# A change to a kernel

A Trainium2 kernel in raw Bass. Each change is traced through the code before it is run; then its result is given, and at the end why.

## The inputs

From the reference program:

~~~python
kernel_name = 'mk_adaln_ffn_d1_seqx_r8_26a2a9'
~~~

The reference program's inputs, by name, type and shape:

~~~text
x: float32 [32, 32, 256]
itok_B_0_7: int32 [32]
L0_cond_Wg: float32 [256, 1024]
L0_cond_Wu: float32 [256, 1024]
L0_cond_Wd: float32 [1024, 256]
L0_cond_Ag: float32 [8, 256, 16]
L0_cond_Bg: float32 [8, 16, 1024]
L0_cond_Au: float32 [8, 256, 16]
L0_cond_Bu: float32 [8, 16, 1024]
L0_cond_Ad: float32 [8, 1024, 16]
L0_cond_Bd: float32 [8, 16, 256]
L0_ffn_ln_w: float32 [256]
L0_ffn_ff_ln_w: float32 [256]
L0_ffn_wq: float32 [256, 2048]
L0_ffn_wk: float32 [256, 512]
L0_ffn_wv: float32 [256, 512]
L0_ffn_wo: float32 [2048, 256]
L0_ffn_wg: float32 [256, 16]
L0_ffn_w1: float32 [16, 256, 256]
L0_ffn_w3: float32 [16, 256, 256]
L0_ffn_w2: float32 [16, 256, 256]
~~~

## The kernel

This version passes the check below. Parts that the changes do not touch are left out, as marked.

~~~python
from contextlib import ExitStack
import numpy as np
import concourse.bass as bass
from concourse import mybir
ALU = mybir.AluOpType
ACT = mybir.ActivationFunctionType
F32 = mybir.dt.float32
F32R = mybir.dt.float32r
I32 = mybir.dt.int32
U32 = mybir.dt.uint32
AX = mybir.AxisListType
P = 128
SEQ = 32
D = 256
KD = D // P
T = 1024
NT = T // P
SPT = P // SEQ
GROUP = 512
# ... lines 20 to 25 stand in the diff
RANK = 16
HEADS, KVH, HD = 32, 8, 64
QPK = HEADS // KVH
KVP = KVH // 2
QKC = (HEADS + KVH) * HD // GROUP
NE, TOPK = 16, 4
EPS = 1e-5
SCALE = 1.0 / 8.0
WG, WU, BG, BU, WD, AD, MCOLS = 0, 256, 512, 640, 768, 1024, 1152
AG, AU, BD, HCOLS = 0, 256, 512, 768
QCHUNKS = (HEADS + 2 * KVH) * HD // GROUP
OCHUNKS = 4
ECOLS = 3 * KD * D
C_COS, C_SIN, C_MASK, C_LN, C_FF, C_EXP, C_EPS, CCOLS = 0, 64, 128, 384, 386, 388, 389, 390
def build(nc, x, seq_adapter, cond_head, cond_w, qkv_w, wo_w, gate_w, expert_w, norms, consts, out):
    with ExitStack() as ctx:
        cursor = [nc.sbuf_base + 31 & ~31]
        def sb(name, shape, dt=F32):
            size = 4 * int(np.prod(shape[1:]))
            t = nc.alloc_sbuf_tensor_at(name, shape, dt, offset=cursor[0])
            cursor[0] += size + 31 & ~31
            assert cursor[0] <= nc.sbuf_usable_end, (name, cursor[0], nc.sbuf_usable_end)
            return t
        def pair(name, shape):
            return sb(name + "_hi", shape, F32R), sb(name + "_lo", shape, F32R)
        def sem(name):
            return ctx.enter_context(nc.semaphore(name))
# ... lines 53 to 58 left out
        seq_ids = sb("seq_ids", [P, NT * SPT], I32)
        part_id = sb("part_id", [P, 1], I32)
        part_f = sb("part_f", [P, 1])
        row_off = sb("row_off", [P, NT * SPT])
        below = sb("below", [P, NT * SPT])
        amask = sb("amask", [P, NT * SPT])
        meansq1 = sb("meansq1", [P, NT])
        shifted1 = sb("shifted1", [P, NT])
        rstd1 = sb("rstd1", [P, NT])
# ... lines 68 to 73 stand in the diff
        overlay = cursor[0]
        x_rows = sb("x_rows", [P, TPG, D])
        head_hi, head_lo = pair("head", [P, HCOLS])
        cw_hi, cw_lo = pair("cw", [P, MH, MCOLS])
# ... lines 78 to 89 left out
        wo_hi, wo_lo = pair("wo", [P, KVP * QPK, D])
        h2T_hi, h2T_lo = pair("h2T", [P, KD, T])
        kT_blk = sb("kT_blk", [P, KVP, SPT, 2, 2, SEQ], F32R)
        v_blk_hi, v_blk_lo = pair("v_blk", [P, KVH, SPT, HD])
# ... lines 94 to 104 left out
        after = cursor[0]
# ... lines 106 to 108 left out
        zmax = sb("zmax", [P, KVH * SPT])
        zsum = sb("zsum", [P, KVH * SPT])
        zinv = sb("zinv", [P, KVP, 2, SPT])
        oT_hi, oT_lo = pair("oT", [P, KVP * QPK, P])
# ... lines 113 to 119 left out
        wtok = sb("wtok", [P, NT, NE])
        wT = sb("wT", [P, P])
        logit = sb("logit", [P, NT, NE])
        top8 = sb("top8", [P, NT, 8])
        topi = sb("topi", [P, NT, 8], U32)
        topi_f = sb("topi_f", [P, NT, TOPK])
        tope = sb("tope", [P, NT, TOPK])
# ... lines 127 to 134 stand in the diff
        mgated = sb("mgated", [P, 2, GROUP])
        mact = sb("mact", [P, 2, GROUP])
        mact_hi, mact_lo = pair("mactp", [P, 2, GROUP])
        assert cursor[0] <= end_of_attention
        w_dram = nc.dram_tensor("moe_weights", (NE, NT, P), F32, kind="Internal").ap()
        ringA = ps("ringA", [P, 2, GROUP])
        ringT = ps("ringT", [P, 2, GROUP])
        wide = ps("wide", [P, 4, GROUP])
        gu = [(ringA[:, 0, :], ringA[:, 1, :]), (ringT[:, 0, :], ringT[:, 1, :])]
# ... lines 144 to 150 left out
        NCH = 1 + MH + QCHUNKS + OCHUNKS + 1
        hi_in = [sem(f"hi_in{i}") for i in range(NCH)]
        lo_done = sem("lo_done")
# ... lines 154 to 163 left out
        c_full = sem("c_full")
# ... lines 165 to 170 left out
        h2T_hi_done, h2T_lo_done = sem("h2T_hi_done"), sem("h2T_lo_done")
        qk_full, qk_read, qk_roped = sem("qk_full"), sem("qk_read"), sem("qk_roped")
        kT_zero, blocks_zero, v_spread = sem("kT_zero"), sem("blocks_zero"), sem("v_spread")
        v_full, v_hi_done, v_lo_done = sem("v_full"), sem("v_hi_done"), sem("v_lo_done")
# ... lines 175 to 178 left out
        o_full, o_normed = sem("o_full"), sem("o_normed")
        oT_full, oT_hi_done, oT_lo_done = sem("oT_full"), sem("oT_hi_done"), sem("oT_lo_done")
        y_full, x1_done = sem("y_full"), sem("x1_done")
# ... lines 182 to 188 stand in the diff
        ew_lo_done = sem("ew_lo_done")
        ew_hi_in = [sem(f"ew_hi_in{i}") for i in range(2)]
        wbc_in = [sem(f"wbc_in{i}") for i in range(2)]
# ... lines 192 to 203 left out
        FIRST_WO = len(chunks)
        per = KVP * QPK // OCHUNKS
        chunks += [(wo_w[:, c * per:(c + 1) * per, :].rearrange("p k n -> p (k n)"),
                    wo_hi[:, c * per:(c + 1) * per, :].rearrange("p k n -> p (k n)"),
                    wo_lo[:, c * per:(c + 1) * per, :].rearrange("p k n -> p (k n)"))
                   for c in range(OCHUNKS)]
        chunks += [(gate_w, wg_hi[:, :, :].rearrange("p k n -> p (k n)"),
                    wg_lo[:, :, :].rearrange("p k n -> p (k n)"))]
        assert len(chunks) == NCH
        def wait(eng, semaphore, value):
            if isinstance(value, int) and value <= 0:
                return
            eng.wait_ge(semaphore, value)
        def xT_bank(g, k):
            return gu[0][k] if g == 0 else wide[:, 3, :]
        def xa_bank(g, i):
            return gu[1][i] if g == 0 else wide[:, 3, :]
# ... lines 221 to 227 stand in the diff
                         ringT[:, c % 2, :].rearrange("p (g s q) -> p g s q", g=QPK, s=SPT))]
            bank = ringT[:, 0, :].rearrange("p (a s k) -> p a s k", a=KVP, s=SPT)
            rows = [slice(j * HD, (j + 1) * HD) for j in range(2)]
            return [(kT_blk[row, :, :, part, j, :], bank[row, :, :, :]) for j, row in enumerate(rows)]
        def o_turned(a, oT):
            return (oT[:, a * QPK:(a + 1) * QPK, :].rearrange("p g (s q) -> p g s q", s=SPT),
                    ringT[:, a % 2, :].rearrange("p (s g q) -> p g s q", s=SPT, g=QPK))
        def lo_part(lo, full, hi):
            return dict(out=lo, in0=full, in1=hi.bitcast(F32), op=ALU.subtract)
        block = ctx.enter_context(nc.Block())
        @block.sync
        def _(sp):
            def raw(n, src, cols):
                wait(sp, lo_done, n - 1)
# ... lines 242 to 253 left out
            def spread_v(t):
                sp.wait_ge(v_lo_done, t + 1)
# ... lines 256 to 260 left out
            sp.wait_ge(blocks_zero, 2)
# ... lines 262 to 276 left out
            with sp.Fori(1, NE // 2) as i:
# ... lines 278 to 290 left out
        def _(pool):
            def load_hi(n):
                pool.dma_start(chunks[n][1], chunks[n][0]).then_inc(hi_in[n], 16)
            for n in range(FIRST_QKV):
# ... lines 295 to 300 stand in the diff
                    pool.wait_ge(ident_zero, 1)
                    pool.affine_select(out=ident[:, :], in_=ident[:, :], compare_op=ALU.not_equal, fill=1.0,
                                       base=0, pattern=[[-1, P]], channel_multiplier=1).then_inc(ident_done, 1)
            def split(n):
# ... lines 305 to 307 left out
                pool.wait_ge(lo_done, n)
                pool.tensor_tensor(**lo_part(lo, staging[:, n % 2, 0:hi.shape[-1]], hi)).then_inc(lo_done, 1)
            for n in range(2, FIRST_WO):
                split(n)
                if n - 2 + FIRST_QKV < FIRST_WO:
                    load_hi(n - 2 + FIRST_QKV)
            load_hi(NCH - 1)
            def row_scales(g):
                cols = slice(g * TPG, (g + 1) * TPG)
                pool.wait_ge(meansq1_done, TPG * (g + 1))
                pool.tensor_scalar(shifted1[:, cols], meansq1[:, cols], EPS, None, ALU.add).then_inc(shifted1_done, 1)
                pool.wait_ge(shifted1_done, g + 1)
                pool.tensor_tensor(rstd1[:, cols], shifted1[:, cols],
                                   cst[:, C_EXP:C_EXP + 1].broadcast_to([P, TPG]), ALU.pow).then_inc(rstd1_done, 1)
# ... lines 322 to 324 left out
            def attention_rows(t):
                wait(pool, kl_full, t)
                pool.tensor_tensor(hrow[:, 1, :], resid[:, t, :], rstd1[:, bass.ds(t, 1)].broadcast_to([P, D]),
                                   ALU.mult).then_inc(h_ready, 1)
            def rope_add(t, c):
# ... lines 330 to 334 left out
                for f in range(2):
                    last = pool.tensor_tensor(rot[:, :, f, :], cos[:, :, f, :], sin[:, :, 1 - f, :], ALU.add)
                last.then_inc(qk_roped, 1)
            def shift(t):
                pool.wait_ge(zmax_done, t + 1)
                zv = z[:, :, :, :].rearrange("p a n k -> p (a n) k")
                pool.tensor_tensor(zv, zv, zmax[:, :].unsqueeze(2).broadcast_to([P, KVH * SPT, SEQ]),
                                   ALU.subtract).then_inc(z_shifted, 1)
            def moe_rows(t):
                pool.wait_ge(meansq2_done, t + 1)
                pool.tensor_tensor(shifted2[:, :], meansq2[:, :], cst[:, C_EPS:C_EPS + 1], ALU.add).then_inc(shifted2_done, 1)
                pool.wait_ge(shifted2_done, t + 1)
                pool.tensor_tensor(rstd2[:, :], shifted2[:, :], cst[:, C_EXP:C_EXP + 1], ALU.pow).then_inc(rstd2_done, 1)
                pool.wait_ge(rstd2_done, t + 1)
                if not (isinstance(t, int) and t == 0):
                    pool.wait_ge(kl_full, t + 4)
                pool.tensor_tensor(hrow[:, 0, :], resid[:, t, :], rstd2[:, 0:1].broadcast_to([P, D]),
                                   ALU.mult).then_inc(h2_ready, 1)
            attention_rows(0)
            attention_rows(1)
            rope_add(0, 0)
# ... lines 356 to 368 stand in the diff
                    attention_rows(t + 2)
                if moe:
                    moe_rows(t - 2)
# ... lines 372 to 375 left out
            attend(0, moe=False)
            for n in range(FIRST_WO, NCH):
                split(n)
            attend(1, moe=False)
            attend(2)
            with pool.Fori(3, NT - 2) as t:
# ... lines 382 to 390 stand in the diff
                               ).then_inc(ew_hi_in[b], 16)
            def expert_lo(e, b, i):
                pool.wait_ge(ew_hi_in[b], 16 * (i + 1))
                pool.wait_ge(ew_raw_in[b], 16 * (i + 1))
                pool.tensor_tensor(**lo_part(ew_lo[:, b, :], ew_raw[:, b, :], ew_hi[:, b, :])).then_inc(ew_lo_done, 1)
# ... lines 396 to 408 stand in the diff
            experts(NE // 2 - 1, last=True)
        @block.scalar
        def _(act_e):
# ... lines 412 to 431 left out
            def rows_out(g):
                act_e.wait_ge(c_full, g + 1)
# ... lines 434 to 439 left out
            def kl_hi(moe, attn):
                if moe is not None:
                    for k in range(KD):
                        last = copy(h2T_hi[:, k, bass.ds(moe * P, P)], kl_bank(moe)[:, k * P:(k + 1) * P],
                                    cst[:, C_FF + k:C_FF + k + 1])
                    last.then_inc(h2T_hi_done, 1)
                if attn is not None:
                    for k in range(KD):
                        last = copy(hT_hi[:, k, :], attn_bank(attn)[:, k * P:(k + 1) * P],
                                    cst[:, C_LN + k:C_LN + k + 1])
                    last.then_inc(hT_hi_done, 1)
            def v_part(t):
                act_e.wait_ge(v_full, t + 1)
                wait(act_e, zsum_done, t)
                wait(act_e, v_spread, 16 * 2 * SPT * t)
                copy(v_hi[:, :], ringA[:, 1, :]).then_inc(v_hi_done, 1)
            def residual_square(t):
                act_e.wait_ge(x1_done, t + 1)
                wait(act_e, shifted2_done, t)
                act_e.wait_ge(meansq1_done, NT) if isinstance(t, int) and t == 0 else wait(act_e, meansq2_done, t)
                act_e.activation(hrow[:, 0, :], resid[:, t, :], ACT.Square, scale=D ** -0.5,
                                 accum_out=meansq2[:, :]).then_inc(meansq2_done, 1)
            def turned_hi(t):
                for c in range(QKC):
                    act_e.wait_ge(qkT_full, QKC * t + c + 1)
                    for dst, src in turned(c, 0, qT_hi):
                        last = copy(dst, src)
                    last.then_inc(qkT_hi_done, 1)
            def outputs_hi(t, a):
                act_e.wait_ge(oT_full, KVP * t + a + 1)
                copy(*o_turned(a, oT_hi)).then_inc(oT_hi_done, 1)
            def attend(t, before=True, attn=True, moe=True, rows=True):
# ... lines 472 to 478 left out
                act_e.activation(zv, zv, ACT.Exp).then_inc(prob_done, 1)
# ... lines 480 to 482 left out
                for j in range(2):
                    act_e.wait_ge(pT_full, 2 * t + j + 1)
                    copy(pT_hi[:, j * 4:(j + 1) * 4, :].rearrange("p a n -> p (a n)"), ringT[:, j, :]).then_inc(pT_hi_done, 1)
# ... lines 486 to 517 left out
            attend(0, before=False, moe=False)
            attend(1, moe=False)
# ... lines 520 to 522 left out
            attend(NT - 2, rows=False)
            attend(NT - 1, attn=False, rows=False)
            residual_square(NT - 2)
            for a in range(KVP):
# ... lines 527 to 538 stand in the diff
                for b in range(2):
                    for s in range(4):
                        step = i * 8 + (4 * b + s)
                        act_e.wait_ge(m_full, step + 1)
                        wait(act_e, m_gated, step - 1)
                        act_e.activation(msilu[:, s % 2, :], gu[1 - s % 2][0], ACT.Silu).then_inc(m_silu, 1)
                        act_e.wait_ge(m_act, step + 1)
                        wait(act_e, m_used, step - 1)
                        copy(mact_hi[:, s % 2, :], mact[:, s % 2, :]).then_inc(m_hi, 1)
            experts(0)
            with act_e.Fori(1, NE // 2) as i:
                experts(i)
        @block.vector
        def _(dve):
            def first_split(n):
# ... lines 554 to 556 left out
                dve.tensor_tensor(**lo_part(lo, staging[:, n, 0:hi.shape[-1]], hi)).then_inc(lo_done, 1)
# ... lines 558 to 567 left out
            dve.tensor_scalar(row_off[:, :], seq_ids[:, :], -float(RANK), part_f[:, 0:1], ALU.mult, ALU.add).then_inc(mask_done, 1)
            dve.wait_ge(mask_done, 2)
            dve.tensor_scalar(below[:, :], row_off[:, :], RANK - 0.5, None, ALU.is_le).then_inc(mask_done, 1)
            dve.wait_ge(mask_done, 3)
# ... lines 572 to 577 stand in the diff
                return dve.tensor_tensor(dst.rearrange("p (s n) -> p s n", n=SEQ), src.rearrange("p (s n) -> p s n", n=SEQ),
                                         picked, ALU.mult)
            def xa_mask(g, i):
                dve.wait_ge(xa_full, 2 * g + i + 1)
# ... lines 582 to 585 left out
            def down_a(g):
                dve.wait_ge(act_used, MH * (g + 1))
                wait(dve, meansq1_done, TPG * g)
                masked(xa[:, 1, :], g, wide[:, 2, :]).then_inc(da_masked, 1)
                dve.wait_ge(da_hi_done, g + 1)
                dve.tensor_tensor(**lo_part(da_lo[:, :], xa[:, 1, :], da_hi[:, :])).then_inc(da_lo_done, 1)
            def hidden(s):
                dve.wait_ge(silu_done, s + 1)
                dve.tensor_tensor(act[:, s % 2, :], silu_g[:, s % 2, :], gu[s % 2][1], ALU.mult).then_inc(act_done, 1)
                dve.wait_ge(act_hi_done, s + 1)
                dve.tensor_tensor(**lo_part(act_lo[:, s % 2, :], act[:, s % 2, :], act_hi[:, s % 2, :])).then_inc(act_lo_done, 1)
            def kl_lo(moe, attn):
                if moe is not None:
                    for k in range(KD):
                        last = dve.scalar_tensor_tensor(
                            out=h2T_lo[:, k, bass.ds(moe * P, P)], in0=kl_bank(moe)[:, k * P:(k + 1) * P],
                            scalar=cst[:, C_FF + k:C_FF + k + 1], in1=h2T_hi[:, k, bass.ds(moe * P, P)].bitcast(F32),
                            op0=ALU.mult, op1=ALU.subtract)
                    last.then_inc(h2T_lo_done, 1)
                if attn is not None:
                    for k in range(KD):
                        last = dve.scalar_tensor_tensor(
                            out=hT_lo[:, k, :], in0=attn_bank(attn)[:, k * P:(k + 1) * P],
                            scalar=cst[:, C_LN + k:C_LN + k + 1], in1=hT_hi[:, k, :].bitcast(F32),
                            op0=ALU.mult, op1=ALU.subtract)
                    last.then_inc(hT_lo_done, 1)
            def rope_products(t, c):
                dve.wait_ge(qk_full, QKC * t + c + 1)
                wait(dve, qk_roped, QKC * t + c - 1)
                heads = GROUP // HD
                src = ringA[:, c % 2, :].rearrange("p (h d) -> p h d", d=HD)
                for dst, col in ((qc, C_COS), (qs, C_SIN)):
# ... lines 618 to 625 stand in the diff
            def residual(t):
                dve.wait_ge(y_full, t + 1)
                dve.tensor_tensor(resid[:, t, :], ringA[:, 0, 0:D], resid[:, t, :], ALU.add).then_inc(x1_done, 1)
            for i in range(2):
# ... lines 630 to 632 left out
            for s in range(MH * NG):
# ... lines 634 to 643 left out
                    dve.wait_ge(hT_hi_done, 1)
                    kl_lo(None, 0)
            rope_products(0, 0)
# ... lines 647 to 653 stand in the diff
                    dve.wait_ge(qkT_hi_done, QKC * t + c + 1)
                    for (hi, src), (lo, _src) in zip(turned(c, 0, qT_hi), turned(c, 1, qT_lo)):
                        last = dve.tensor_tensor(**lo_part(lo, src, hi))
                    last.then_inc(qkT_lo_done, 1)
            def rows_low(moe, attn):
                if moe is not None:
                    dve.wait_ge(h2T_hi_done, moe + 1)
                if attn is not None:
                    dve.wait_ge(hT_hi_done, attn + 1)
                kl_lo(moe, attn)
            def outputs_low(t, a):
                dve.wait_ge(oT_hi_done, KVP * t + a + 1)
                dve.tensor_tensor(**lo_part(o_turned(a, oT_lo)[0], o_turned(a, oT_hi)[1], o_turned(a, oT_hi)[0])
                                  ).then_inc(oT_lo_done, 1)
            def probs_low(t, j):
                dve.wait_ge(pT_hi_done, 2 * t + j + 1)
                half = slice(j * 4, (j + 1) * 4)
                dve.tensor_tensor(**lo_part(pT_lo[:, half, :].rearrange("p a n -> p (a n)"), ringT[:, j, :],
                                            pT_hi[:, half, :].rearrange("p a n -> p (a n)"))).then_inc(pT_lo_done, 1)
            def mask_scores(t):
                dve.wait_ge(s_full, t + 1)
                dve.wait_ge(v_spread, 16 * 2 * SPT * (t + 1))
                mask = cst[:, C_MASK:C_MASK + 2 * P].unsqueeze(1).broadcast_to([P, KVP, 2 * P])
                zv = z[:, :, :, :].rearrange("p a n k -> p a (n k)")
                for part, more in ((0, mask), (1, zv)):
# ... lines 679 to 681 left out
                    dve.scalar_tensor_tensor(out=zv, in0=src, scalar=SCALE, in1=more,
                                             op0=ALU.mult, op1=ALU.add).then_inc(z_masked, 1)
                dve.wait_ge(z_masked, 2 * t + 2)
                dve.tensor_reduce(zmax[:, :], z[:, :, :, :].rearrange("p a n k -> p (a n) k"), AX.X, ALU.max).then_inc(zmax_done, 1)
            def sums(t):
                dve.wait_ge(prob_done, t + 1)
                dve.tensor_reduce(zsum[:, :], z[:, :, :, :].rearrange("p a n k -> p (a n) k"), AX.X, ALU.add).then_inc(zsum_done, 1)
                dve.wait_ge(zsum_done, t + 1)
                dve.reciprocal(zinv[:, :, :, :].rearrange("p a j s -> p (a j s)"), zsum[:, :]).then_inc(zinv_done, 1)
            def norm(t):
                dve.wait_ge(o_full, t + 1)
                dve.wait_ge(zinv_done, t + 1)
                for a in range(KVP):
                    inv = zinv[:, a, :, :].unsqueeze(3).broadcast_to([P, 2, SPT, HD])
                    dve.tensor_tensor(o_rows[:, :, a, :].rearrange("p s (j d) -> p j s d", j=2),
                                      wide[:, a, :].rearrange("p (j s d) -> p j s d", j=2, s=SPT), inv, ALU.mult).then_inc(o_normed, 1)
            def attend(t, before=True, attn=True, moe=True, rows=True):
# ... lines 699 to 722 left out
                if rows or moe:
                    rows_low(t - 2 if moe else None, t + 2 if rows else None)
                if before:
                    residual(t - 1)
# ... lines 727 to 733 stand in the diff
            with dve.Fori(3, NT - 2) as t:
                attend(t)
            attend(NT - 2, rows=False)
# ... lines 737 to 778 stand in the diff
                        step = i * 8 + (4 * b + s)
                        dve.wait_ge(m_silu, step + 1)
                        if s == 0:
                            dve.wait_ge(wbc_in[b], (i + 1) * 16)
                        n = s // 2
                        dve.tensor_tensor(mgated[:, s % 2, :], msilu[:, s % 2, :], wbc[:, b, n * GROUP:(n + 1) * GROUP],
                                          ALU.mult).then_inc(m_gated, 1)
                        dve.wait_ge(m_gated, step + 1)
                        dve.tensor_tensor(mact[:, s % 2, :], mgated[:, s % 2, :], gu[1 - s % 2][1], ALU.mult).then_inc(m_act, 1)
                        dve.wait_ge(m_hi, step + 1)
                        dve.tensor_tensor(**lo_part(mact_lo[:, s % 2, :], mact[:, s % 2, :], mact_hi[:, s % 2, :])).then_inc(m_lo, 1)
            experts(0)
            with dve.Fori(1, NE // 2) as i:
# ... lines 792 to 794 left out
            for h in range(4):
                dve.tensor_tensor(resid[:, 2 * h:2 * h + 2, :].rearrange("p t d -> p (t d)"), wide[:, h, :],
                                  x_fin[:, 2 * h:2 * h + 2, :].rearrange("p t d -> p (t d)"), ALU.add).then_inc(out_rows, 1)
        @block.tensor
        def _(pe):
            def product(out, st, mv, first, last):
                terms = ((st[0], mv[0]), (st[0], mv[1]), (st[1], mv[0]))
                for i, (a, b) in enumerate(terms):
                    mm = pe.matmul(out, a, b, start=first and i == 0, stop=last and i == 2, skip_group_check=True)
                return mm
            def turn_x(g, k):
# ... lines 806 to 808 left out
                for i in range(TPG):
                    mm = pe.transpose(xT_bank(g, k)[:, i * P:(i + 1) * P], x_rows[:, i, k * P:(k + 1) * P], ident[:, :])
                mm.then_inc(xT_full, 1)
            def x_adapters(g, i):
                pe.wait_ge(xT_lo_done, KD * (g + 1))
                pe.wait_ge(lo_done, 1)
                if g > 0 and i > 0:
                    pe.wait_ge(xa_masked, 2 * g + i)
                for k in range(KD):
                    c = (AG, AU)[i] + k * P
                    mm = product(xa_bank(g, i), (head_hi[:, c:c + P], head_lo[:, c:c + P]),
                                 (xT[g][0][:, k, :], xT[g][1][:, k, :]), k == 0, k == KD - 1)
                mm.then_inc(xa_full, 1)
            def gate_up(s):
                g, m = s // MH, s % MH
                pe.wait_ge(lo_done, 2 + m)
# ... lines 825 to 833 left out
                for i, c in enumerate((BG, BU)):
                    pe.wait_ge(xa_lo_done, 2 * g + i + 1)
                    mm = product(gu[m % 2][i], (cw_hi[:, m, c:c + P], cw_lo[:, m, c:c + P]),
                                 (xa_parts[g][0][:, i, :], xa_parts[g][1][:, i, :]), False, True)
                mm.then_inc(pair_full, 1)
            def down(s):
# ... lines 840 to 843 left out
                for i in range(TPG):
                    tok = slice(i * P, (i + 1) * P)
                    product(wide[:, i // 2, (i % 2) * D:(i % 2 + 1) * D], (act_hi[:, h, tok], act_lo[:, h, tok]),
                            (cw_hi[:, m, WD:WD + D], cw_lo[:, m, WD:WD + D]), m == 0 and i % 2 == 0, False)
                mm = product(wide[:, 2, :], (cw_hi[:, m, AD:AD + P], cw_lo[:, m, AD:AD + P]),
                             (act_hi[:, h, :], act_lo[:, h, :]), m == 0, m == MH - 1)
                mm.then_inc(act_used, 1)
            def down_b(g):
                pe.wait_ge(da_lo_done, g + 1)
                for i in range(TPG):
                    tok = slice(i * P, (i + 1) * P)
                    mm = product(wide[:, i // 2, (i % 2) * D:(i % 2 + 1) * D], (da_hi[:, tok], da_lo[:, tok]),
                                 (head_hi[:, BD:BD + D], head_lo[:, BD:BD + D]), False, i % 2 == 1)
                mm.then_inc(c_full, 1)
            def rows_turned(moe, attn):
                if moe is not None:
                    pe.wait_ge(h2_ready, moe + 1)
                    for k in range(KD):
                        mm = pe.transpose(kl_bank(moe)[:, k * P:(k + 1) * P], hrow[:, 0, k * P:(k + 1) * P], ident[:, :])
                if attn is not None:
                    pe.wait_ge(h_ready, attn + 1)
                    for k in range(KD):
                        mm = pe.transpose(attn_bank(attn)[:, k * P:(k + 1) * P], hrow[:, 1, k * P:(k + 1) * P], ident[:, :])
                mm.then_inc(kl_full, 1)
            def project(t, c):
                if isinstance(t, int) and t == 0:
                    pe.wait_ge(lo_done, FIRST_QKV + c + 1)
                if c == 0:
                    pe.wait_ge(hT_lo_done, t + 1)
                    wait(pe, x1_done, t - 2)
                    if isinstance(t, int) and t == 0:
                        pe.wait_ge(act_done, MH * NG - 1)
                elif c == 1:
                    wait(pe, v_lo_done, t)
                else:
                    pe.wait_ge(qk_read, QKC * t + c - 1)
                for k in range(KD):
                    mm = product(ringA[:, c % 2, :], (hT_hi[:, k, :], hT_lo[:, k, :]),
                                 (qkvw_hi[:, c, k, :], qkvw_lo[:, c, k, :]), k == 0, k == KD - 1)
                mm.then_inc(qk_full if c < QKC else v_full, 1)
            def turn_qk(t, c):
                pe.wait_ge(qk_roped, QKC * t + c + 1)
                if isinstance(t, int) and t == 0 and c == 0:
                    pe.wait_ge(act_done, MH * NG)
# ... lines 888 to 891 left out
                for n in range(GROUP // P):
                    mm = pe.transpose(ringT[:, c % 2, n * P:(n + 1) * P], qr[:, c, n * P:(n + 1) * P], ident[:, :])
                mm.then_inc(qkT_full, 1)
            def scores(t):
                if isinstance(t, int) and t == 0:
                    pe.wait_ge(meansq1_done, NT)
                wait(pe, o_normed, KVP * t)
                for a in range(KVP):
                    pe.wait_ge(qkT_lo_done, QKC * t + a + 2)
                    bank = wide[:, a, :].rearrange("p (x s k) -> p x s k", x=4, s=SPT)
                    for s in range(SPT):
                        k_ = kT_blk[:, a, s, :, :, :].rearrange("p x j k -> p (x j k)")
                        for i, qT in enumerate((qT_hi, qT_lo)):
                            mm = pe.matmul(bank[:, :, s, :], qT[:, a, s, :], k_, start=i == 0, stop=i == 1, skip_group_check=True)
                mm.then_inc(s_full, 1)
            def turn_p(t, j, before):
                if j == 0:
                    pe.wait_ge(prob_done, t + 1)
                if before:
                    pe.wait_ge(oT_lo_done, KVP * (t - 1) + 3 + j)
# ... lines 912 to 915 left out
                for a in range(KVP):
                    n = j * 4 + a
                    rows = z[:, n // 2, (n % 2) * SPT:(n % 2 + 1) * SPT, :].rearrange("p s k -> p (s k)")
                    mm = pe.transpose(ringT[:, j, a * P:(a + 1) * P], rows, ident[:, :])
                mm.then_inc(pT_full, 1)
            def heads_out(t):
                pe.wait_ge(v_lo_done, t + 1)
                pe.wait_ge(v_spread, 16 * 2 * SPT * (t + 1))
                for h in range(KVH):
# ... lines 925 to 927 left out
                    mm = product(wide[:, h // 2, (h % 2) * D:(h % 2 + 1) * D], (pT_hi[:, h, :], pT_lo[:, h, :]), v_, True, True)
                mm.then_inc(o_full, 1)
            def turn_o(t, a):
                pe.wait_ge(o_normed, KVP * t + a + 1)
                if a < 2 and isinstance(t, int) and t == NT - 1:
                    pe.wait_ge(*((pT_lo_done, 2 * NT) if a == 0 else (h2T_lo_done, NT - 2)))
                elif a == 0:
                    pe.wait_ge(qkT_lo_done, QKC * (t + 2))
                elif a == 1:
                    if not isinstance(t, int) or t + 2 < NT:
                        pe.wait_ge(hT_lo_done, t + 3)
                    if isinstance(t, int):
                        wait(pe, h2T_lo_done, t - 1)
                else:
                    pe.wait_ge(oT_lo_done, KVP * t + a - 1)
                for s in range(SPT):
                    mm = pe.transpose(ringT[:, a % 2, s * P:(s + 1) * P], o_rows[:, s, a, :], ident[:, :])
                mm.then_inc(oT_full, 1)
            def attention_out(t, part, attn=True):
                if part == 0:
                    pe.wait_ge(oT_lo_done, KVP * (t + 1))
                    if isinstance(t, int) and t == 0:
                        pe.wait_ge(lo_done, FIRST_WO + OCHUNKS)
                    if attn:
                        pe.wait_ge(qk_read, QKC * (t + 3))
                    else:
                        pe.wait_ge(x1_done, t)
                for n in range(part * QPK, (part + 1) * QPK):
                    mm = product(ringA[:, 0, 0:D], (oT_hi[:, n, :], oT_lo[:, n, :]), (wo_hi[:, n, :], wo_lo[:, n, :]),
                                 n == 0, n == KVP * QPK - 1)
                if part == KVP - 1:
                    mm.then_inc(y_full, 1)
# ... lines 960 to 964 left out
            for s in range(MH * NG):
# ... lines 966 to 977 left out
                elif s == ROWS_STEP:
                    rows_turned(None, 0)
            project(0, 0)
            down(MH * NG - 1)
            project(0, 1)
            down_b(1)
            for c in range(2, QCHUNKS):
                project(0, c)
            for c in range(QKC):
# ... lines 987 to 992 stand in the diff
                    project(t + 1, 0)
                if before:
                    turn_o(t - 1, 0)
                    turn_o(t - 1, 1)
                if attn:
                    project(t + 1, 1)
                if before:
                    turn_o(t - 1, 2)
                if attn:
                    project(t + 1, 2)
                if before:
# ... lines 1004 to 1009 stand in the diff
                    project(t + 1, 4)
                heads_out(t)
                if attn:
                    project(t + 1, QKC)
                for c in range(QKC):
                    if before and c < KVP - 1:
                        attention_out(t - 1, c, attn)
# ... lines 1017 to 1020 left out
                elif moe:
                    pe.wait_ge(pT_lo_done, 2 * (t + 1))
                if rows or moe:
                    rows_turned(t - 2 if moe else None, t + 2 if rows else None)
                if before:
                    attention_out(t - 1, KVP - 1, attn)
            attend(0, before=False, moe=False)
            attend(1, moe=False)
            attend(2)
            with pe.Fori(3, NT - 2) as t:
# ... lines 1031 to 1056 stand in the diff
                        tok = slice(n * GROUP, (n + 1) * GROUP)
                        mm = product(gu[1 - j][i], (ew_hi[:, b, c:c + P], ew_lo[:, b, c:c + P]),
                                     (h2T_hi[:, k, tok], h2T_lo[:, k, tok]), k == 0, k == KD - 1)
                mm.then_inc(m_full, 1)
            def down_e(e, b, n, j, last=False):
                pe.wait_ge(m_lo, e * 4 + (2 * n + j + 1))
                c = (2 * KD + j) * D
                for i in range(TPG):
                    tile = n * TPG + i
                    tok = slice(i * P, (i + 1) * P)
                    mm = product(wide[:, tile // 2, (tile % 2) * D:(tile % 2 + 1) * D], (mact_hi[:, j, tok], mact_lo[:, j, tok]),
                                 (ew_hi[:, b, c:c + D], ew_lo[:, b, c:c + D]), False, last)
                mm.then_inc(m_used, 1)
            def seed(tiles):
# ... lines 1071 to 1086 stand in the diff
                        b2, n2, j2 = STEPS[s + 2]
                        gate_up_e(i * 2 + b2, b2, n2, j2)
# ... lines 1089 to 1095 stand in the diff
            experts(NE // 2 - 1, last=True)
            pe.wait_ge(m_used, 4 * NE)
            pe.nop().then_inc(acc_full, 1)
_INPUTS = ["x", "seq_adapter", "cond_head", "cond_w", "qkv_w", "wo_w", "gate_w", "expert_w", "norms", "consts"]
def lay_out(inputs):
# ... lines 1101 to 1116 left out
    gate = ktiles(i["L0_ffn_wg"]).reshape(P, KD * NE)
# ... lines 1118 to 1141 left out
~~~

## The check

Each version is built for the chip and then run in the instruction-level simulator with its race detector on. The run must end, and the outputs must be finite and agree with the reference within bounds. A version can fail by a data race, a semaphore race, a deadlock, NaN or inf, wrong values, a read of memory that it has not written, or a refusal by the build. The simulator fills memory that was never written with NaN and refuses most reads of bytes that still belong to an earlier tile.

## Change 1, to the kernel above

~~~diff
--- before.py
+++ after.py
@@ -20,6 +20,8 @@
 NG = T // GROUP
 TPG = GROUP // P
 X_STEP, XA_STEP, ROWS_STEP = 2, 4, 12
+ROUTE = (0, NT - 2, NT)
+ROUTE_STEPS = 10
 HID = 1024
 MH = HID // P
 NAD = 8
@@ -68,6 +70,8 @@
         meansq2 = sb("meansq2", [P, 1])
         shifted2 = sb("shifted2", [P, 1])
         rstd2 = sb("rstd2", [P, 1])
+        eidx = sb("eidx", [P, NE], I32)
+        eidx_f = sb("eidx_f", [P, NE])
         wg_hi, wg_lo = pair("wgate", [P, KD, NE])
         qkv_at = cursor[0]
         qkvw_hi, qkvw_lo = pair("qkvw", [P, QCHUNKS, KD, GROUP])
@@ -127,8 +131,6 @@
         gsum = sb("gsum", [P, NT])
         ginv = sb("ginv", [P, NT])
         gate = sb("gate", [P, NT, TOPK])
-        eidx = sb("eidx", [P, NE], I32)
-        eidx_f = sb("eidx_f", [P, NE])
         hit = sb("hit", [P, NT, TOPK, NE])
         x_fin = sb("x_fin", [P, NT, D])
         msilu = sb("msilu", [P, 2, GROUP])
@@ -182,7 +184,7 @@
         meansq2_done, shifted2_done, rstd2_done = sem("meansq2_done"), sem("shifted2_done"), sem("rstd2_done")
         logit_full, logit_done = sem("logit_full"), sem("logit_done")
         route_step, top_exp = sem("route_step"), sem("top_exp")
-        eidx_done = sem("eidx_done")
+        eidx_done, eidx_f_done = sem("eidx_done"), sem("eidx_f_done")
         wT_full, wT_done, w_out = sem("wT_full"), sem("wT_done"), sem("w_out")
         seed_done = sem("seed_done")
         ew_raw_in = [sem(f"ew_raw_in{i}") for i in range(2)]
@@ -221,7 +223,7 @@
         def attn_bank(t):
             return wide[:, 3, D:2 * D] if isinstance(t, int) and t == 0 else ringT[:, 1, D:2 * D]
         def kl_bank(moe):
-            return ringT[:, 0, :] if isinstance(moe, int) and moe == NT - 1 else ringT[:, 1, :]
+            return wide[:, 3 - (moe - (NT - 2)), :] if isinstance(moe, int) and moe >= NT - 2 else ringT[:, 1, :]
         def turned(c, part, qT):
             if c > 0:
                 return [(qT[:, c - 1, :, :].rearrange("p s (g q) -> p g s q", g=QPK),
@@ -295,6 +297,7 @@
                 load_hi(n)
                 if n == 0:
                     pool.memset(ident[:, :], 0.0).then_inc(ident_zero, 1)
+                    pool.iota(eidx[:, :], pattern=[[1, NE]], base=0, channel_multiplier=0).then_inc(eidx_done, 1)
                     pool.iota(part_id[:, :], pattern=[[0, 1]], base=0, channel_multiplier=1).then_inc(mask_step, 1)
                     pool.memset(cst[:, C_EXP:C_EXP + 1], -0.5).then_inc(powers_set, 1)
                     pool.memset(cst[:, C_EPS:C_EPS + 1], EPS).then_inc(powers_set, 1)
@@ -356,13 +359,13 @@
             pool.wait_ge(act_used, MH * NG)
             pool.memset(kT_blk[:, :, :, :, :, :].rearrange("p a s x j k -> p (a s x j k)").bitcast(F32), 0.0).then_inc(kT_zero, 1)
             rope_add(0, 1)
-            pool.wait_ge(c_full, NG)
-            for n in range(FIRST_WO, FIRST_WO + OCHUNKS):
-                load_hi(n)
             rope_add(0, 2)
             row_scales(1)
             rope_add(0, 3)
+            pool.memset(v_blk_lo[:, :, :, :].rearrange("p h s d -> p (h s d)").bitcast(F32), 0.0).then_inc(blocks_zero, 1)
             rope_add(0, 4)
+            for n in range(FIRST_WO, FIRST_WO + OCHUNKS):
+                load_hi(n)
             pool.wait_ge(rstd1_done, NG)
             def attend(t, moe=True, rows=True, attn=True):
                 if rows:
@@ -382,9 +385,7 @@
                 attend(t)
             attend(NT - 2, rows=False)
             attend(NT - 1, rows=False, attn=False)
-            moe_rows(NT - 2)
-            moe_rows(NT - 1)
-            def expert_split(e, b, first=False):
+            def expert_load(e, b, first=False):
                 if not first:
                     pool.wait_ge(m_used, 4 * (e - 1))
                 pool.dma_start(ew_hi[:, b, :], expert_w[bass.ds(e, 1), :, :].rearrange("o p n -> (o p) n")
@@ -396,13 +397,16 @@
             def experts(i, first=False, last=False):
                 for b in range(2):
                     e = i * 2 + b
-                    if not (last and b == 1):
-                        expert_split(e + 1, 1 - b, first and b == 0)
+                    if not (last and b == 1) and not (first and b == 0):
+                        expert_load(e + 1, 1 - b)
                         expert_lo(e + 1, 1 - b, i + b)
             pool.wait_ge(v_full, NT)
-            pool.iota(eidx[:, :], pattern=[[1, NE]], base=0, channel_multiplier=0).then_inc(eidx_done, 1)
-            expert_split(0, 0, True)
+            expert_load(0, 0, True)
             expert_lo(0, 0, 0)
+            moe_rows(NT - 2)
+            expert_load(1, 1, True)
+            expert_lo(1, 1, 0)
+            moe_rows(NT - 1)
             experts(0, first=True)
             with pool.Fori(1, NE // 2 - 1) as i:
                 experts(i)
@@ -527,12 +531,16 @@
                 outputs_hi(NT - 1, a)
             act_e.wait_ge(kl_full, NT + 3)
             kl_hi(NT - 2, None)
+            def route_exp(g):
+                ts = slice(ROUTE[g], ROUTE[g + 1])
+                act_e.wait_ge(route_step, ROUTE_STEPS * g + 2)
+                act_e.activation(tope[:, ts, :].rearrange("p t k -> p (t k)"), gate[:, ts, :].rearrange("p t k -> p (t k)"),
+                                 ACT.Exp).then_inc(top_exp, 1)
+            route_exp(0)
             residual_square(NT - 1)
             act_e.wait_ge(kl_full, NT + 4)
             kl_hi(NT - 1, None)
-            act_e.wait_ge(route_step, 3)
-            act_e.activation(tope[:, :, :].rearrange("p t k -> p (t k)"), gate[:, :, :].rearrange("p t k -> p (t k)"),
-                             ACT.Exp).then_inc(top_exp, 1)
+            route_exp(1)
             act_e.wait_ge(wT_full, 1)
             copy(wT[:, :], wide[:, 3, 0:P]).then_inc(wT_done, 1)
             def experts(i):
@@ -572,6 +580,8 @@
             dve.scalar_tensor_tensor(out=amask[:, :], in0=row_off[:, :], scalar=0.0, in1=below[:, :],
                                      op0=ALU.is_ge, op1=ALU.mult).then_inc(mask_done, 1)
             dve.wait_ge(mask_done, 4)
+            dve.wait_ge(eidx_done, 1)
+            dve.tensor_copy(eidx_f[:, :], eidx[:, :]).then_inc(eidx_f_done, 1)
             first_split(1)
             def masked(dst, g, src):
                 picked = amask[:, g * TPG * SPT:(g + 1) * TPG * SPT].unsqueeze(2).broadcast_to([P, TPG * SPT, SEQ])
@@ -618,8 +628,6 @@
                     table = cst[:, col:col + HD].unsqueeze(1).broadcast_to([P, heads, HD])
                     last = dve.tensor_tensor(dst[:, c % 2, :].rearrange("p (h d) -> p h d", d=HD), src, table, ALU.mult)
                 last.then_inc(qk_read, 1)
-            def zero_blocks(blk):
-                dve.memset(blk[:, :, :, :].rearrange("p h s d -> p (h s d)").bitcast(F32), 0.0).then_inc(blocks_zero, 1)
             def v_low(t):
                 dve.wait_ge(v_hi_done, t + 1)
                 dve.tensor_tensor(**lo_part(v_lo[:, :], ringA[:, 1, :], v_hi[:, :])).then_inc(v_lo_done, 1)
@@ -647,7 +655,7 @@
             down_a(1)
             for c in range(1, QKC - 1):
                 rope_products(0, c)
-            zero_blocks(v_blk_hi)
+            dve.memset(v_blk_hi[:, :, :, :].rearrange("p h s d -> p (h s d)").bitcast(F32), 0.0).then_inc(blocks_zero, 1)
             rope_products(0, QKC - 1)
             def turned_low(t):
                 for c in range(QKC):
@@ -727,7 +735,6 @@
             v_low(0)
             turned_low(0)
             rows_low(None, 1)
-            zero_blocks(v_blk_lo)
             attend(0, before=False, moe=False)
             attend(1, moe=False)
             attend(2)
@@ -737,42 +744,46 @@
             attend(NT - 1, attn=False, rows=False)
             for a in range(KVP):
                 outputs_low(NT - 1, a)
+            def route(g):
+                ts, n = slice(ROUTE[g], ROUTE[g + 1]), ROUTE[g + 1] - ROUTE[g]
+                done = ROUTE_STEPS * g
+                dve.wait_ge(logit_full, g + 1)
+                dve.tensor_copy(logit[:, ts, :].rearrange("p t e -> p (t e)"), ringA[:, 1, ROUTE[g] * NE:ROUTE[g + 1] * NE]
+                                ).then_inc(logit_done, 1)
+                dve.wait_ge(logit_done, g + 1)
+                for t in range(ROUTE[g], ROUTE[g + 1]):
+                    last = dve.max(top8[:, t, :], logit[:, t, :])
+                last.then_inc(route_step, 1)
+                dve.wait_ge(route_step, done + 1)
+                dve.tensor_tensor(gate[:, ts, :], top8[:, ts, 0:TOPK], top8[:, ts, 0:1].broadcast_to([P, n, TOPK]),
+                                  ALU.subtract).then_inc(route_step, 1)
+                for t in range(ROUTE[g], ROUTE[g + 1]):
+                    last = dve.max_index(topi[:, t, :], top8[:, t, :], logit[:, t, :])
+                last.then_inc(route_step, 1)
+                dve.wait_ge(route_step, done + 3)
+                dve.tensor_copy(topi_f[:, ts, :], topi[:, ts, 0:TOPK]).then_inc(route_step, 1)
+                dve.wait_ge(route_step, done + 4)
+                hits = hit[:, ts, :, :].rearrange("p t k e -> p (t k) e")
+                dve.tensor_tensor(hits, topi_f[:, ts, :].rearrange("p t k -> p (t k)").unsqueeze(2).broadcast_to([P, n * TOPK, NE]),
+                                  eidx_f[:, :].unsqueeze(1).broadcast_to([P, n * TOPK, NE]), ALU.is_equal).then_inc(route_step, 1)
+                dve.wait_ge(top_exp, g + 1)
+                dve.tensor_reduce(gsum[:, ts], tope[:, ts, :], AX.X, ALU.add).then_inc(route_step, 1)
+                dve.wait_ge(route_step, done + 6)
+                dve.reciprocal(ginv[:, ts], gsum[:, ts]).then_inc(route_step, 1)
+                dve.wait_ge(route_step, done + 7)
+                dve.tensor_tensor(gate[:, ts, :], tope[:, ts, :], ginv[:, ts].unsqueeze(2).broadcast_to([P, n, TOPK]),
+                                  ALU.mult).then_inc(route_step, 1)
+                dve.wait_ge(route_step, done + 8)
+                dve.tensor_tensor(hits, hits, gate[:, ts, :].rearrange("p t k -> p (t k)").unsqueeze(2).broadcast_to(
+                    [P, n * TOPK, NE]), ALU.mult).then_inc(route_step, 1)
+                dve.wait_ge(route_step, done + 9)
+                dve.tensor_reduce(wtok[:, ts, :], hit[:, ts, :, :].rearrange("p t k e -> p t e k"), AX.X, ALU.add).then_inc(route_step, 1)
+            dve.wait_ge(eidx_f_done, 1)
             rows_low(NT - 2, None)
+            route(0)
             residual(NT - 1)
             rows_low(NT - 1, None)
-            dve.wait_ge(logit_full, 1)
-            dve.tensor_copy(logit[:, :, :].rearrange("p t e -> p (t e)"), ringA[:, 1, 0:NT * NE]).then_inc(logit_done, 1)
-            dve.wait_ge(logit_done, 1)
-            for t in range(NT):
-                last = dve.max(top8[:, t, :], logit[:, t, :])
-            last.then_inc(route_step, 1)
-            dve.wait_ge(route_step, 1)
-            for t in range(NT):
-                last = dve.max_index(topi[:, t, :], top8[:, t, :], logit[:, t, :])
-            last.then_inc(route_step, 1)
-            dve.tensor_tensor(gate[:, :, :], top8[:, :, 0:TOPK], top8[:, :, 0:1].broadcast_to([P, NT, TOPK]),
-                              ALU.subtract).then_inc(route_step, 1)
-            dve.wait_ge(route_step, 3)
-            dve.tensor_copy(topi_f[:, :, :], topi[:, :, 0:TOPK]).then_inc(route_step, 1)
-            dve.wait_ge(eidx_done, 1)
-            dve.tensor_copy(eidx_f[:, :], eidx[:, :]).then_inc(route_step, 1)
-            dve.wait_ge(route_step, 5)
-            dve.tensor_tensor(hit[:, :, :, :].rearrange("p t k e -> p (t k) e"),
-                              topi_f[:, :, :].rearrange("p t k -> p (t k)").unsqueeze(2).broadcast_to([P, NT * TOPK, NE]),
-                              eidx_f[:, :].unsqueeze(1).broadcast_to([P, NT * TOPK, NE]), ALU.is_equal).then_inc(route_step, 1)
-            dve.wait_ge(top_exp, 1)
-            dve.tensor_reduce(gsum[:, :], tope[:, :, :], AX.X, ALU.add).then_inc(route_step, 1)
-            dve.wait_ge(route_step, 7)
-            dve.reciprocal(ginv[:, :], gsum[:, :]).then_inc(route_step, 1)
-            dve.wait_ge(route_step, 8)
-            dve.tensor_tensor(gate[:, :, :], tope[:, :, :], ginv[:, :].unsqueeze(2).broadcast_to([P, NT, TOPK]),
-                              ALU.mult).then_inc(route_step, 1)
-            dve.wait_ge(route_step, 9)
-            hits = hit[:, :, :, :].rearrange("p t k e -> p (t k) e")
-            dve.tensor_tensor(hits, hits, gate[:, :, :].rearrange("p t k -> p (t k)").unsqueeze(2).broadcast_to(
-                [P, NT * TOPK, NE]), ALU.mult).then_inc(route_step, 1)
-            dve.wait_ge(route_step, 10)
-            dve.tensor_reduce(wtok[:, :, :], hit[:, :, :, :].rearrange("p t k e -> p t e k"), AX.X, ALU.add).then_inc(route_step, 1)
+            route(1)
             def experts(i):
                 for b in range(2):
                     for s in range(4):
@@ -987,6 +998,15 @@
                 turn_qk(0, c)
             pe.wait_ge(qkT_lo_done, 4)
             rows_turned(None, 1)
+            def logits(tiles, last=False):
+                for t in tiles:
+                    pe.wait_ge(h2T_lo_done, t + 1)
+                    for k in range(KD):
+                        tok = slice(t * P, (t + 1) * P)
+                        mm = product(ringA[:, 1, t * NE:(t + 1) * NE], (h2T_hi[:, k, tok], h2T_lo[:, k, tok]),
+                                     (wg_hi[:, k, :], wg_lo[:, k, :]), k == 0, k == KD - 1)
+                if last:
+                    mm.then_inc(logit_full, 1)
             def attend(t, before=True, attn=True, moe=True, rows=True):
                 scores(t)
                 if attn:
@@ -1004,6 +1024,10 @@
                     turn_o(t - 1, 3)
                 if attn:
                     project(t + 1, 3)
+                else:
+                    pe.wait_ge(lo_done, NCH)
+                    pe.wait_ge(v_lo_done, NT)
+                    logits(range(NT - 3))
                 turn_p(t, 0, before)
                 turn_p(t, 1, before)
                 if attn:
@@ -1031,26 +1055,13 @@
                 attend(t)
             attend(NT - 2, rows=False)
             attend(NT - 1, attn=False, rows=False)
-            for a in range(KVP):
-                turn_o(NT - 1, a)
-            pe.wait_ge(oT_lo_done, KVP * NT)
-            rows_turned(NT - 2, None)
-            for a in range(KVP):
-                attention_out(NT - 1, a, False)
-            rows_turned(NT - 1, None)
-            pe.wait_ge(h2T_lo_done, NT)
-            pe.wait_ge(lo_done, NCH)
-            for t in range(NT):
-                for k in range(KD):
-                    tok = slice(t * P, (t + 1) * P)
-                    mm = product(ringA[:, 1, t * NE:(t + 1) * NE], (h2T_hi[:, k, tok], h2T_lo[:, k, tok]),
-                                 (wg_hi[:, k, :], wg_lo[:, k, :]), k == 0, k == KD - 1)
-            mm.then_inc(logit_full, 1)
             def gate_up_e(e, b, n, j):
                 step = e * 4 + (2 * n + j)
                 if n == 0 and j == 0:
                     pe.wait_ge(ew_lo_done, e + 1)
                 wait(pe, m_act, step - 1)
+                if isinstance(e, int) and step == 1:
+                    pe.wait_ge(logit_done, 2)
                 for i in range(2):
                     for k in range(KD):
                         c = (i * KD + k) * D + j * P
@@ -1071,16 +1082,28 @@
                 for tile in tiles:
                     pe.matmul(wide[:, tile // 2, (tile % 2) * D:(tile % 2 + 1) * D], ident[:, :], resid[:, tile, :],
                               start=tile % 2 == 0, stop=False, skip_group_check=True)
+            STEPS = [(b, n, j) for b in range(2) for n in range(2) for j in range(2)]
+            turn_o(NT - 1, 0)
+            turn_o(NT - 1, 1)
+            logits([NT - 3], True)
+            turn_o(NT - 1, 2)
+            turn_o(NT - 1, 3)
+            pe.wait_ge(x1_done, 4)
+            seed(range(4))
+            rows_turned(NT - 2, None)
+            for a in range(KVP):
+                attention_out(NT - 1, a, False)
+            logits([NT - 2])
             gate_up_e(0, 0, 0, 0)
-            pe.wait_ge(logit_done, 1)
-            pe.wait_ge(o_normed, SPT * NT)
+            rows_turned(NT - 1, None)
+            logits([NT - 1], True)
             pe.wait_ge(x1_done, NT)
-            seed(range(NT - 2))
-            pe.wait_ge(route_step, 11)
+            seed(range(4, NT - 2))
+            gate_up_e(0, *STEPS[1])
+            pe.wait_ge(route_step, ROUTE_STEPS * 2)
             pe.transpose(wide[:, 3, 0:P], wtok[:, :, :].rearrange("p t e -> p (t e)"), ident[:, :]).then_inc(wT_full, 1)
             pe.wait_ge(wT_done, 1)
             seed(range(NT - 2, NT))
-            STEPS = [(b, n, j) for b in range(2) for n in range(2) for j in range(2)]
             def experts(i, last=False):
                 for s, (b, n, j) in enumerate(STEPS):
                     if s + 2 < len(STEPS):
@@ -1089,7 +1112,6 @@
                     elif not last:
                         gate_up_e(i * 2 + 2, *STEPS[s + 2 - len(STEPS)])
                     down_e(i * 2 + b, b, n, j, last and b == 1)
-            gate_up_e(0, *STEPS[1])
             experts(0)
             with pe.Fori(1, NE // 2 - 1) as i:
                 experts(i)
~~~

### Trace

1. Hunks in order (NT=8, KVP=4, QKC=5, NE=16).
- `ROUTE = (0, 6, 8)`, `ROUTE_STEPS = 10`.
- `eidx` and `eidx_f` are allocated above `qkv_at`, and leave the later routing area.
- New semaphore `eidx_f_done`.
- `kl_bank(6)` = `wide[:, 3]`, `kl_bank(7)` = `wide[:, 2]`.
- Pool: the `eidx` iota moves to the start.
- Pool: the `wo_hi` loads move behind `rope_add(0, 4)`, the `c_full` wait goes, and the `v_blk_lo` memset is added.
- Pool: `moe_rows(6)` and `moe_rows(7)` leave their place; `expert_split` is renamed.
- Pool: expert loads 0 and 1 are interleaved with `moe_rows`.
- ACT: the Exp is split into `route_exp(0)` and `route_exp(1)`.
- DVE: early `eidx_f` copy; `zero_blocks` is removed and the `v_blk_hi` memset inlined.
- DVE: routing becomes `route(0)` and `route(1)`, reading `ringA[:, 1]`.
- PE: `logits()` is added; tiles 0 to 4 run inside `attend(7)`.
- PE: the tail is reordered (seed, `gate_up_e`, waits on `logit_done`, `x1_done`, `route_step`).

2. `eidx`. The iota increments `eidx_done`; the DVE waits for 1 before the copy, and `dve.wait_ge(eidx_f_done, 1)` stands before `route(0)`. Growth is 128 bytes; the total cannot be formed from the printed lines.

3. The dropped `pool.wait_ge(c_full, NG)`. Can `wo_hi` or `v_blk_lo` be written while the first phase still uses those bytes? Both writes now follow `row_scales(1)`, which waits `meansq1_done >= 8`. The scalar `rows_out(1)` begins with `wait_ge(c_full, 2)`, so `down_b(1)` and its `da_lo_done` wait lie upstream, provided `rows_out` raises `meansq1_done`; its body is left out. `blocks_zero` still gets two increments and the sync engine waits for 2, which only both can meet.

4. `route_step` in one `route(g)`: max 1, subtract 2, max_index 3, `topi_f` 4, is_equal 5, `gsum` 6, `ginv` 7, `gate` 8, `hits` 9, `wtok` 10. That matches `ROUTE_STEPS`. `route_exp(g)` waits 2 and 12, the subtracts. The second write of `gate` follows `top_exp >= g+1`. The PE waits 20 before transposing `wtok`. The DVE is the only incrementer, and each same-engine read has its wait.

5. `logits(range(5))` in `attend(7)`. The last reader of `ringA[:, 1]` is `v_low(7)`, covered by `pe.wait_ge(v_lo_done, NT)`. The gate weights are covered by `lo_done >= NCH`. It needs `h2T_lo_done` up to 5, and tile 4 is produced in `attend(6)`. `v_low(7)` must precede `mask_scores(7)`, which waits on `v_spread`, so it does not depend on the PE work that follows. Each tile's group (16 columns, `start` at k=0) ends before the next `start` clears the bank's bits; finished data stays readable.

6. `wide` in the PE tail.
- `seed(range(4))` writes banks 0 and 1, `rows_turned(6)` writes bank 3. `turn_o(7, 3)` has waited `o_normed >= 32`, so `norm(7)` has read all four banks.
- `rows_turned(7)` writes bank 2 under the same wait.
- `seed(range(4, 6))` rewrites bank 2 after `logits([7])` waited `h2T_lo_done >= 8`, which follows `h2T_hi_done >= 8`.
- The `wtok` transpose into bank 3 follows `h2T_lo_done >= 7`; `seed(6, 7)` follows `wT_done`.
- The removed `oT_lo_done >= 32` wait guarded `ringT[:, 1]`, which `rows_turned(6)` no longer writes.

7. First expert steps. `gate_up_e(0, 0, 0, 0)` writes both `ringT` banks after `attention_out(7, 0)` waited `oT_lo_done >= 32`, and reads tokens 0 to 511 (tiles 0 to 3). Step 1 writes both `ringA` banks after `x1_done >= 8` and `logit_done >= 2`. Both readers are finished by then.

8. Pool order and cycles. `moe_rows(6)` waits `kl_full >= 10`, met in `attend(7)`; `moe_rows(7)` waits 11, raised by `rows_turned(6)`. ACT runs `kl_hi(6)`, `route_exp(0)`, `residual_square(7)`; the DVE runs `rows_low(6)`, `route(0)`, `residual(7)`. `route(0)` needs `logit_full >= 1`, raised before `rows_turned(6)`, so no cycle forms there. `ew_lo_done` keeps its sequence 0, 1, 2. The two `expert_lo` calls now block `moe_rows` on `ew_raw_in`; the sync lines that raise it are left out.

9. Routing buffers. `route(0)` writes `logit` to `hit` and `wtok` before `y_full` reaches 8, while `attention_out(7)` may still read `wo` and `oT`. What these buffers overlay is decided in lines left out.

10. `ringA[:, 1]` between `route(0)` and `logits([NT - 2])`.
- The DVE copy reads columns 0:96 after `logit_full >= 1` and raises `logit_done` to 1.
- PE order: `logits([5], True)`, two `turn_o`, seed, `rows_turned(6)`, four `attention_out(7, a)`, then `logits([6])`, which writes columns 96:112 of the same 512-column fp32 bank on all 128 partitions.
- Is that write ordered against the copy? The PE's waits in between are `o_normed` 31 and 32, `oT_lo_done` up to 32, `x1_done` 4 and 7, `h2_ready >= 7`, and `h2T_lo_done >= 7`.
- The DVE raises `o_normed`, `x1_done` 7 and `oT_lo_done` 32 before `rows_low(6)`. `h2T_lo_done` 7 comes from `rows_low(6)`, the call directly before `route(0)`. `h2_ready` 7 comes from the Pool and depends on `residual(6)`.
- The only printed PE wait on `logit_done` is for 2, in step 1 of `gate_up_e`, after this write.
- In the other direction, the copy waits only for `logit_full >= 1`, raised earlier.
- The end of `rows_low(6)` therefore releases both the copy and the matmuls. The Trainium skill, "PSUM — Partial Sum Buffer", states that a TensorE write and a VectorE read in one bank and quadrant collide even on disjoint columns, and that guarding must go by bank. These two accesses share a bank and nothing orders them.

11. `logits([7])` writes columns 112:128 after `h2T_lo_done >= 8`, raised by `rows_low(7)`, which follows `route(0)` and its `logit_done >= 1` wait. `route(1)` reads 96:128 after `logit_full >= 2`. That pair is ordered both ways.

12. Weighing. Step 10 is a missing order present on every schedule: the PE write of `ringA[:, 1, 96:112]` against the DVE read of `ringA[:, 1, 0:96]`. The bytes are disjoint, so values may survive, and the failure expected is the bank conflict itself. Steps 8 and 9 rest on unseen lines and rank below it. The forecast is a data race on that PSUM bank.

Verdict before the run: it fails with a data race (chance of passing: 20 in 100).

### Result

The version failed with a data race.

~~~text
PsumBankConflict: PSUM bank conflict (core 0): PE WRITE(ringA) and the earlier DVE READ(ringA) both use PSUM bank 1, partitions 0-31, and nothing orders them: the earlier instruction is DVE instruction #350 and engine PE is only synchronized with DVE instructions through #349.
Prior Instruction I-1840 : DVE TensorCopy wait:S[logit_full]>=1 out=[dt.float32@logit_123_set:[[128, 128], [1, 96]]] in=[dt.float32@ringA_set+512:[[1024, 128], [1, 96]]]  update:S[logit_done]++1
Current Instruction I-4231 :  PE Matmult wait:S[h2T_lo_done]>=7 out=[dt.float32@ringA_set+608:[[1024, 128], [1, 16]]] in=[dt.float32r@wgate_hi_67_set:[[32, 128], [1, 16]], dt.float32r@h2T_hi_96_set+768:[[2048, 128], [1, 128]]] start_tensor_calc=True stop_tensor_calc=False tile_size=(128, 128) tile_position=(0, 0) 
~~~

## Trying a fix

Step 10 found this fault: I-1840 is the copy of `ringA[:, 1]` columns 0:96 in `route(0)`, and I-4231, at offset 608, is `logits([NT - 2])` writing columns 96:112. The PE must wait for `logit_done >= 1` before that write.

~~~diff
--- before.py
+++ after.py
@@ -1094,4 +1094,5 @@
             for a in range(KVP):
                 attention_out(NT - 1, a, False)
+            pe.wait_ge(logit_done, 1)
             logits([NT - 2])
             gate_up_e(0, 0, 0, 0)
~~~

The wait puts the PE write after the DVE copy has finished, so bank 1 has one user at a time. No cycle forms: the copy needs `logit_full >= 1` and `rows_low(NT - 2)`, both fed by PE work already issued. The later `logit_done` increment needs `logit_full` at 2, raised after this wait. What remains is a hidden second fault: the unseen sync loads behind `expert_lo(1, 1, 0)` or the overlay of the routing buffers. A pass is more likely than not. Chance of passing: 82 in 100.

The patched version passed the check.

The run confirms that the added wait removes the reported conflict; the patched version was not run on a chip. It cures the fault: the copy itself raises `logit_done`. It gives up the overlap of that copy with `logits([NT - 2])` and with the PE work behind it. Another place to mend is the DVE: the copy and its `logit_done` wait could stand before `rows_low(NT - 2, None)`, so that `h2T_lo_done` at 7 would follow the copy; this was not run. The overlays and the sync loads were not tested alone.

## Why change 1 failed

The deciding rule is in the message and in the Trainium skill, "PSUM — Partial Sum Buffer": two engines must be kept apart by bank and quadrant, not by address. Before the change, all logits were written before the single `logit_full` increment, and `pe.wait_ge(logit_done, 1)` preceded the bank's next write.

On trn2 the fault would act whenever the two accesses overlap (not run): that page reports error status 1004 and mostly wrong data for the colliding reader, on disjoint columns too.

The trace in hindsight. Step 10 decided it, naming both accesses, their columns and the end of `rows_low(6)`, which releases both.

Step 12 is too mild in "The bytes are disjoint, so values may survive": on a chip, the skill page says, colliding readers mostly get wrong data.

Steps 3, 8 and 9 rested on left-out lines and said so; step 5 inferred the place of `v_low(7)`, whose call is left out, and step 2 could not form the space total. The patched version adds one wait and leaves the rest as it was, so the dropped `c_full` wait, the `ew_raw_in` blocking, the routing overlays and the space passed the build and the simulator, though no run tested any of them alone.

To carry over. When results in one PSUM bank are produced and read out in instalments, check that each later matmul that shares the bank and a 32-partition quadrant with a read is ordered against that read, before it or after it, even where the columns are disjoint. To come after it, the matmul needs a wait on the read's own semaphore or on one raised by work that is ordered after the read. A wait on the reader engine's previous instruction does not cover it.
